# A change to a kernel

A Trainium2 kernel in Tile for eight cores. Each change is traced through the code before it is run; then its result is given, and at the end why.

## The kernel

This version passes the check below. Parts that the changes do not touch are left out, as marked.

~~~python
import numpy as np
import ml_dtypes
import concourse.bass as bass
from concourse import mybir
AF = mybir.ActivationFunctionType
ALU = mybir.AluOpType
AX = mybir.AxisListType
BF = mybir.dt.bfloat16
F16 = mybir.dt.float16
F32 = mybir.dt.float32
N = 1354
T = 170
H = 85
R8 = 8
NP = T * R8
D = 256
E = 8
FF = 1024
CAP = 271
GROUPS = [list(range(8))]
def input_shard_spec():
    ax = ("core_a", "core_b", "hbm")
    return {
        "L0_ffn_wq": (None, ax),
        "L0_ffn_wk": (None, ax),
        "L0_ffn_wv": (None, ax),
        "L0_ffn_bq": (ax,),
        "L0_ffn_bk": (ax,),
    }
def kernel(tc, ins, outs):
    nc = tc.nc
    out = outs[0]
    V, S, G, PE, SY = nc.vector, nc.scalar, nc.gpsimd, nc.tensor, nc.sync
# ... lines 34 to 37 left out
    def st(shape, dt, name):
        return sb.tile(shape, dt, name=name)
    def pm(shape, dt=F32):
        return pp.tile(shape, dt, name="m", tag="m", bufs=mbufs[0])
    def pc(shape, dt=F32):
        return pp.tile(shape, dt, name="c", tag="c", bufs=cbufs[0])
    def sync_dep(a, b):
        tc.add_manual_dep(a.ins, b.ins.name,
                          mybir.DependencyInfo(mybir.DependencyClass.Sync, mybir.DependencyReason.DATA),
                          reason="order")
    CT, CI, CS, CL = 128, 213, 597, 597 + E * T
    CW = CL + 64
    c16 = np.zeros((128, CW), np.float16)
    c16[:, 0:128] = np.eye(128)
    c16[:85, CT:CT + 85] = np.triu(np.ones((85, 85)))
    c16[:, CI:CI + 384] = np.arange(1, 385)[None, :]
    for e in range(8):
        c16[e, CS + e * T:CS + (e + 1) * T] = 1.0
        c16[:, CL + e * 8:CL + e * 8 + e] = 1.0
    cst_d = nc.inline_tensor(c16, name="cst16")
    pid = SY.partition_id()
    vpid = V.partition_id()
    base = SY.snap(pid * T)
    off6 = nc.s_assert_within(SY.snap(pid * T + 164 - ((pid + 1) // 8) * 6), 0, 1348,
                              skip_runtime_bounds_check_because="164 + 170 * pid, and 1348 for the last core")
    def load_rows(dst, src):
        a = SY.dma_start(out=dst[:, 0, :], in_=src[bass.ds(base, H), :])
        SY.dma_start(out=dst[0:79, 1, :], in_=src[bass.ds(base + H, 79), :])
        SY.dma_start(out=dst[79:85, 1, :], in_=src[bass.ds(off6, 6), :])
    xo = st([H, 2, D], BF, "xo")
    load_rows(xo, ins["x"])
    ad = sb.tile([H, 2, NP], BF, name="ad", tag="big2", bufs=1)
    V.memset(ad[:, :, N:NP], 0.0)
    SY.dma_start(out=ad[:, 0, 0:N], in_=ins["adj"][bass.ds(base, H), :])
    SY.dma_start(out=ad[0:79, 1, 0:N], in_=ins["adj"][bass.ds(base + H, 79), :])
    SY.dma_start(out=ad[79:85, 1, 0:N], in_=ins["adj"][bass.ds(off6, 6), :])
    gw0 = st([H, D], BF, "gw0")
    S.dma_start(out=gw0[:], in_=ins["L0_gnn_W"][:].unsqueeze(0).to_broadcast([H, D]))
    cst = st([128, CW], F16, "cst")
    S.dma_start(out=cst[:], in_=cst_d[:])
    ident = cst[:, 0:128]
    tri_ = cst[0:85, CT:CT + 85]
    iota = cst[0:85, CI:CI + 384]
    idb = st([128, 128], BF, "idb")
    V.tensor_copy(idb[:], ident)
    ltr = st([128, 8], F32, "ltr")
    def col2(name, src):
        t = st([128, 2], BF, name)
        S.dma_start(out=t[:], in_=src.rearrange("(k p) -> p k", p=128))
        return t, st([128, 2], F32, name + "f")
    g1c_, g1c = col2("g1c", ins["L0_ffn_ln1_g"][:])
    b1c_, b1c = col2("b1c", ins["L0_ffn_ln1_b"][:])
# ... lines 90 to 104 left out
    won = st([128, 2, D], BF, "won")
    bvc = st([128, 2], BF, "bvc")
    bor = st([1, D], BF, "bor")
    SY.dma_start(out=wog[:], in_=ins["L0_ffn_wo"].rearrange("(q g) n -> q g n", g=2))
    SY.dma_start(out=won[:], in_=ins["L0_ffn_wo"].rearrange("(k p) n -> p k n", p=128))
    SY.dma_start(out=bvc[:], in_=ins["L0_ffn_bv"].rearrange("(k p) -> p k", p=128))
    SY.dma_start(out=bor[:], in_=ins["L0_ffn_bo"][:].unsqueeze(0))
    rw0 = st([128, 2, 8], BF, "rw0")
    rb0 = st([1, 8], BF, "rb0")
    rw1 = st([128, 2, 8], BF, "rw1")
    rb1 = st([1, 8], BF, "rb1")
    eb1 = st([128, FF], BF, "eb1")
    G.memset(eb1[:], 0.0)
    eb2 = st([128, D], BF, "eb2")
    G.memset(eb2[:], 0.0)
    fb1 = st([128, FF], BF, "fb1")
    G.memset(fb1[:], 0.0)
    fb2 = st([128, D], BF, "fb2")
    G.memset(fb2[:], 0.0)
    gW = st([128, 2, D], BF, "gW")
    alb = st([128, D], BF, "alb")
    arb = st([128, D], BF, "arb")
    g2r = st([H, D], BF, "g2r")
    b2r = st([H, D], BF, "b2r")
    def late_loads():
        return [
            (g2r[:], ins["L0_ffn_ln2_g"][:].unsqueeze(0).to_broadcast([H, D])),
            (b2r[:], ins["L0_ffn_ln2_b"][:].unsqueeze(0).to_broadcast([H, D])),
            (rw0[:], ins["L0_ffn_router_w"].rearrange("(k p) n -> p k n", p=128)),
            (rb0[:], ins["L0_ffn_router_b"][:].unsqueeze(0)),
            (eb1[0:8], ins["L0_ffn_b1"][:]),
            (eb2[0:8], ins["L0_ffn_b2"][:]),
            (gW[:], ins["L1_gnn_W"].rearrange("(k p) n -> p k n", p=128)),
            (alb[:], ins["L1_gnn_attn_l"].rearrange("n o -> (n o)").unsqueeze(0).to_broadcast([128, D])),
            (arb[:], ins["L1_gnn_attn_r"].rearrange("n o -> (n o)").unsqueeze(0).to_broadcast([128, D])),
            (rw1[:], ins["L1_ffn_Wg"].rearrange("(k p) n -> p k n", p=128)),
            (rb1[:], ins["L1_ffn_bg"][:].unsqueeze(0)),
            (fb1[0:8], ins["L1_ffn_b1"][:]),
            (fb2[0:8], ins["L1_ffn_b2"][:]),
        ]
# ... lines 145 to 147 left out
    V.memset(onesf[:], 1.0)
    onesq = st([128, 128], F16, "onesq")
    V.memset(onesq[:], 1.0)
    mhalf = st([128, 4], F32, "mhalf")
    V.memset(mhalf[:], -0.5)
    warm = st([1, 4], F32, "warm")
    V.memset(warm[:], 0.0)
    w1 = [[sb.tile([128, 2, FF], BF, name=f"w1_0_{e}", tag=f"wsh{e}", bufs=1) for e in range(E)],
          [st([128, 2, FF], BF, f"w1_1_{e}") for e in range(E)]]
    w2 = [[st([128, 8, D], BF, f"w2_0_{e}") for e in range(E)], [None] * E]
    wnames = [("L0_ffn_w1", "L0_ffn_w2"), ("L1_ffn_W1", "L1_ffn_W2")]
    chain = []
    def weight_dma(dst, src, after=None):
        d = SY.dma_start(out=dst, in_=src)
        if after is not None and not chain:
            sync_dep(d, after)
        if len(chain) >= 4:
            sync_dep(d, chain[-4])
        chain.append(d)
        return d
    def load_w1(l, e, after=None):
        src = ins[wnames[l][0]][e].rearrange("(k p) f -> p k f", p=128)
        for k in range(2):
            weight_dma(w1[l][e][:, k], src[:, k], after)
    def load_w2(l, e, after=None):
        src = ins[wnames[l][1]][e].rearrange("(f p) d -> p f d", p=128)
        for k in range(2):
            weight_dma(w2[l][e][:, 4 * k:4 * k + 4], src[:, 4 * k:4 * k + 4], after)
    def ln_stats(src, tag, eps_mul=1.0, eps_add=1e-5):
        mv = st([H, 2, 2], F32, "mv" + tag)
        for h in range(2):
            bs = st([H, 6], F32, f"bs{tag}{h}")
            V.bn_stats(bs[:], src[:, h, :])
            V.bn_aggr(mv[:, h, :], bs[:])
        ve = st([H, 2], F32, "ve" + tag)
        V.tensor_scalar(out=ve[:], in0=mv[:, :, 1], scalar1=eps_mul, scalar2=eps_add, op0=ALU.mult, op1=ALU.add)
        rs = st([H, 2], F32, "rs" + tag)
        G.tensor_tensor(out=rs[:], in0=ve[:], in1=mhalf[0:H, 0:2], op=ALU.pow)
        return mv, rs
    def normalize(dst, src, mv, rs):
        for h in range(2):
            i_ = V.tensor_scalar(out=dst[:, h, :], in0=src[:, h, :], scalar1=mv[:, h, 0:1], scalar2=rs[:, h:h + 1],
                                 op0=ALU.subtract, op1=ALU.mult)
        return i_
    def to_cols(z, tag, gc=None, bc=None):
        zt = st([128, 2, T], F16, "zt" + tag)
        p = pm([128, 2, 1024], F16)
        for k in range(2):
            for h in range(2):
                PE.transpose(p[:, k, h * 128:h * 128 + H], z[:, h, k * 128:(k + 1) * 128], ident[0:H, 0:H])
        if gc is None:
            V.tensor_copy(zt[:].rearrange("p k (h f) -> p k h f", h=2),
                          p[:, :, 0:256].rearrange("p k (h f) -> p k h f", h=2)[:, :, :, 0:H])
        else:
            for k in range(2):
                V.tensor_scalar(out=zt[:, k, :].rearrange("p (h f) -> p h f", h=2),
                                in0=p[:, k, 0:256].rearrange("p (h f) -> p h f", h=2)[:, :, 0:H], scalar1=gc[:, k:k + 1], scalar2=bc[:, k:k + 1],
                                op0=ALU.mult, op1=ALU.add)
        return zt
# ... lines 207 to 209 left out
    war = st([128, 2, 2, 128], F16, "war")
    def gnn_prep(after):
        first = G.tensor_copy(wax[:, :, 0:D], gW[:])
        sync_dep(first, after)
        for k in range(2):
            for i, ab in enumerate((alb, arb)):
                d_ = G.tensor_tensor(out=junk[:], in0=gW[:, k, :], in1=ab[:], op=ALU.mult)
                sync_dep(d_, first)
                S.activation(junk[:], junk[:], AF.Copy, accum_out=wa[:, k, i:i + 1])
        G.tensor_copy(wax[:, :, D:D + 2], wa[:])
        for k in range(2):
            for i in range(2):
                G.tensor_copy(war[:, k, i, :], wa[:, k, i:i + 1].to_broadcast([128, 128]))
    qa = sb.tile([128, NP], F16, name="qa", tag="qa", bufs=1)
    ka = sb.tile([128, NP], F16, name="ka", tag="ka", bufs=1)
    va = st([128, 11, 80], F16, "va")
    G.memset(va[:], 1.0)
    G.memset(va[:, 10, :], 0.0)
    G.memset(va[0:74, 10, 32:80], 1.0)
    G.memset(bqk[32:33, 1:2], 1.0)
    selb = st([128, E * T], BF, "selb")
    G.tensor_copy(selb[:], cst[:, CS:CS + E * T])
    ptl = [st([128, 384], F16, f"ptl{i}") for i in range(2)]
    for i in range(2):
        G.memset(ptl[i][:], 0.0)
    mvx, rsx = ln_stats(xo, "x")
    xn = st([H, 2, D], F16, "xn")
    normalize(xn, xo, mvx, rsx)
    xw = st([H, 2, D], F16, "xw")
    V.tensor_tensor(out=xw[:], in0=xn[:], in1=gw0[:].unsqueeze(1).to_broadcast([H, 2, D]), op=ALU.mult)
    xall = sb.tile([H, R8, 2, D], F16, name="xall", tag="gat", bufs=1)
    with tc.collective(replica_groups=GROUPS, shared_outs=[xall[:]], sems=1) as cc:
        inc = cc.remote_dma_broadcast_einops(xall[:], xw[:], remote_sem=cc.sems[0], repeat="R p h f -> S p R h f")
        cc.wait_inc(cc.sems[0], inc, acquire=[xall[:]])
    adjT = st([H, 16, T], BF, "adjT")
    for g in range(4):
        p = pp.tile([128, 4, 256], BF, name="m", tag="m", bufs=mbufs[0])
# ... lines 247 to 253 left out
            V.tensor_copy(a_dst, a_src)
        else:
            S.activation(a_dst, a_src, AF.Copy)
    x1 = sb.tile([H, 2, D], F32, name="x1", tag="r0", bufs=1)
    for h in range(2):
        p = pc([H, D])
        for jt in range(16):
            PE.matmul(p[:], adjT[:, jt, h * H:(h + 1) * H], xall[:, jt // 2, jt % 2, :], start=jt == 0, stop=jt == 15)
        V.tensor_tensor(out=x1[:, h, :], in0=p[:], in1=xo[:, h, :], op=ALU.add)
    EPS = 1e-5
    mv1, rs1 = ln_stats(x1, "1", 1.0 + EPS, EPS * EPS)
    z1 = st([H, 2, D], F16, "z1")
    zn1 = normalize(z1, x1, mv1, rs1)
    for (a_, b_) in ((g1c, g1c_), (b1c, b1c_)):
        sync_dep(S.activation(a_[:], b_[:], AF.Copy), zn1)
    hnT = to_cols(z1, "1", g1c, b1c)
    hall = sb.tile([128, 2, NP], F16, name="hall", tag="big", bufs=1)
    with tc.collective(replica_groups=GROUPS, shared_outs=[hall[:]], sems=1) as cc:
        o_ = hall[:].rearrange("p k (h r f) -> p k h r f", h=2, r=8)
        i_ = hnT[:].rearrange("p k (h f) -> p k h f", h=2)
        incs = 0
        for k in range(2):
            incs += cc.remote_dma_broadcast_einops(o_[:, k], i_[:, k], remote_sem=cc.sems[0],
                                                   repeat="R p h f -> S p h R f")
        cc.wait_inc(cc.sems[0], incs, acquire=[hall[:]])
    ve1 = st([H, 2], F32, "ve1r")
    V.tensor_scalar(out=ve1[:], in0=mv1[:, :, 1], scalar1=EPS, scalar2=None, op0=ALU.add)
    rr1 = st([H, 2], F32, "rr1")
    G.tensor_tensor(out=rr1[:], in0=ve1[:], in1=mhalf[0:H, 0:2], op=ALU.pow)
    hres = sb.tile([H, 2, D], F32, name="hres", tag="r1", bufs=1)
    normalize(hres, x1, mv1, rr1)
    sc = 1.0 / np.sqrt(32.0)
    sync_dep(S.activation(bqkf[:], bqk[:], AF.Copy), zn1)
    bqs = st([128, 1], F32, "bqs")
    sync_dep(S.activation(bqs[:], bqk[:, 0:1], AF.Copy, scale=float(sc)), zn1)
    first_qk = None
    for h in range(2):
        for (w_, dst) in ((wq2, qa), (wk2, ka)):
# ... lines 292 to 301 left out
            else:
                V.tensor_scalar(out=ka[:, cols].rearrange("p (c n) -> p c n", c=2), in0=p[:, :, 0:340],
                                scalar1=bqkf[:, 1:2], scalar2=None, op0=ALU.add)
    pv = pc([128, 11, 32])
    for t in range(11):
        n = 128 if t < 10 else 74
        for k in range(2):
            PE.matmul(pv[0:n, t, :], hall[:, k, t * 128:t * 128 + n], wv[:, k, :], start=k == 0, stop=k == 1)
    S.activation(va[:, 0:10, 0:32], pv[:, 0:10, :], AF.Copy)
    S.activation(va[0:74, 10, 0:32], pv[0:74, 10, :], AF.Copy)
    for e in range(E):
        load_w1(0, e, first_qk)
    for (d_, s_) in late_loads():
        weight_dma(d_, s_)
    for e in range(E):
        load_w2(0, e)
    pools[1].__exit__(None, None, None)
    pools[1] = tc.psum_pool(name="pa", bufs=1)
    pa_ = pools[1].__enter__()
    QC = [(0, 384), (384, 384), (768, 384), (1152, 208)]
    mx = st([128, 11, 4], F32, "mx")
    mx16 = st([128, 11], F16, "mx16")
    ctxs = sb.tile([48, 2, 680], F32, name="ctxs", tag="big2", bufs=1)
    sums = st([128, 2, H], F32, "sums")
    ctxg = st([128, 2, 2, H], F32, "ctxg")
    last = []
    pend_rows = []
    def score_steps(c):
        q0, qn = QC[c]
        tiles = [(t, min(128, q0 + qn - t * 128)) for t in range(q0 // 128, -(-(q0 + qn) // 128))]
        def unit(t, n, u):
            w = 340 if u < 3 else 334
            p = pa_.tile([128, 512], F32, name="sm", tag="sm", bufs=3)
            PE.matmul(p[0:n, 0:w], qa[64:128, t * 128:t * 128 + n], ka[64:128, u * 340:u * 340 + w],
                      start=True, stop=True)
            last.append(p)
            V.reduce_max(mx[0:n, t, u:u + 1], p[0:n, 0:w], axis=AX.X)
            if u == 3:
                V.reduce_max(mx16[0:n, t:t + 1], mx[0:n, t, :], axis=AX.X)
        def row(t, n, j):
            p = last[-1]
            m = min(64, n - 64 * j)
            PE.matmul(p[0:80, 352:352 + m], mx16[64 * j:64 * j + m, t:t + 1].to_broadcast([m, 80]),
                      ident[64 * j:64 * j + m, 64 * j:64 * j + m], start=True, stop=True)
            c0 = t * 128 + 64 * j
            S.activation(qa[32:33, c0:c0 + m], p[32:33, 352:352 + m], AF.Copy, scale=-1.0)
        steps = []
        for (t, n) in tiles:
            for u in range(4):
                steps.append(lambda t=t, n=n, u=u: unit(t, n, u))
                if u in (1, 2) and pend_rows:
                    steps.append(lambda a=pend_rows.pop(0): row(*a))
            pend_rows.extend([(t, n, 0), (t, n, 1)])
        while pend_rows:
            steps.append(lambda a=pend_rows.pop(0): row(*a))
        return steps
    def attend_steps(c):
        q0, qn = QC[c]
        box = {}
        def sim(kt):
            n = 128 if kt < 10 else 74
            p = pa_.tile([128, 512], F32, name="st", tag="st", bufs=3)
            PE.matmul(p[0:n, 0:qn], ka[0:64, kt * 128:kt * 128 + n], qa[0:64, q0:q0 + qn], start=True, stop=True)
            box[kt] = sb.tile([128, 384], F16, name="pt", tag="pt", bufs=5) if kt < 10 else ptl[c % 2]
            S.activation(box[kt][0:n, 0:qn], p[0:n, 0:qn], AF.Exp)
        def pvm(kt):
            if kt == 0:
                box["acc"] = pa_.tile([128, 2, 512], F32, name="acc", tag="acc", bufs=1)
            for j in range(2):
                PE.matmul(box["acc"][0:80, j, 0:qn], va[64 * j:64 * j + 64, kt, :], box[kt][64 * j:64 * j + 64, 0:qn],
                          start=kt == 0, stop=kt == 10)
            if kt == 10:
                f = ctxs[:].rearrange("p h n -> p (h n)")[:, q0:q0 + qn]
                S.activation(f, box["acc"][0:48, 0, 0:qn], AF.Copy)
                V.tensor_tensor(out=f, in0=f, in1=box["acc"][0:48, 1, 0:qn], op=ALU.add)
        steps = []
        for kt in range(11):
            steps.append(lambda kt=kt: sim(kt))
            if kt >= 2:
                steps.append(lambda kt=kt: pvm(kt - 2))
        for kt in (9, 10):
            steps.append(lambda kt=kt: pvm(kt))
        return steps
    def interleave(a, b):
        done = 0
        for i, f in enumerate(a):
            f()
            want = (i + 1) * len(b) // len(a)
            while done < want:
                b[done]()
                done += 1
        for f in b[done:]:
            f()
    xa = st([H, 2, D], F32, "xa")
    ctxn = st([128, 2, 2, H], F16, "ctxn")
    rsum = st([128, 2, H], F32, "rsum")
    def send_ctx(h):
        cs = ctxs[:, h, :].rearrange("p (s f) -> p s f", s=8)
        with tc.collective(replica_groups=GROUPS, shared_outs=[sums[:, h, :], ctxg[:, h]], sems=1) as cc:
            i1 = cc.remote_dma_broadcast_einops(ctxg[:, h], cs[0:32], remote_sem=cc.sems[0],
                                                rearrange="R (p g) S f -> S (R p) g f", sizes={"g": 2})
            i2 = cc.remote_dma_broadcast_einops(sums[:, h, :], cs[32:48], remote_sem=cc.sems[0],
                                                rearrange="R p S f -> S (R p) f")
            cc.wait_inc(cc.sems[0], i1 + i2, acquire=[sums[:, h, :], ctxg[:, h]])
    boe = st([1, D], F16, "boe")
    def after_attn(h):
        V.reciprocal(rsum[:, h, :], sums[:, h, :])
        V.tensor_tensor(out=ctxn[:, h], in0=ctxg[:, h], in1=rsum[:, h, :].unsqueeze(1).to_broadcast([128, 2, H]),
                        op=ALU.mult)
        p = pc([H, D])
        for g in range(2):
            PE.matmul(p[:], ctxn[:, h, g, :], wog[:, g, :], start=g == 0, stop=False)
        PE.matmul(p[:], ones16[:, 0:H], boe[:], start=False, stop=True)
        V.tensor_tensor(out=xa[:, h, :], in0=p[:], in1=hres[:, h, :], op=ALU.add)
    for f in score_steps(0):
        f()
    interleave(attend_steps(0), score_steps(1))
    interleave(attend_steps(1), score_steps(2))
    interleave(attend_steps(2), score_steps(3))
    for f in attend_steps(3):
        f()
    send_ctx(0)
    send_ctx(1)
    pools[1].__exit__(None, None, None)
    pools[1] = tc.psum_pool(name="pb", bufs=1)
    pp = pools[1].__enter__()
    mbufs[0], cbufs[0] = 1, 3
    pb = pc([1, D])
    for k in range(2):
        PE.matmul(pb[:], bvc[:, k:k + 1], won[:, k, :], start=k == 0, stop=k == 1)
    V.tensor_tensor(out=boe[:], in0=pb[:], in1=bor[:], op=ALU.add)
    for h in range(2):
        after_attn(h)
    mv2, rs2 = ln_stats(xa, "2")
    z2 = st([H, 2, D], F16, "z2")
    normalize(z2, xa, mv2, rs2)
    h2 = st([128, 2, D], F16, "h2")
    G.memset(h2[64:128], 0.0)
    for h in range(2):
        V.tensor_tensor(out=h2[0:H, h], in0=z2[:, h], in1=g2r[:], op=ALU.mult)
        V.tensor_tensor(out=h2[0:H, h], in0=h2[0:H, h], in1=b2r[:], op=ALU.add)
    h2T = to_cols(h2[0:H], "2")
    xr = st([H, 2, D], F32, "xr")
    xra = G.tensor_tensor(out=xr[:], in0=x1[:], in1=xa[:], op=ALU.add)
    def router(hT, rw, rb, tag):
        lg = st([H, 2, 8], F32, "lg" + tag)
        top = st([H, 2, 8], F32, "top" + tag)
        p = pc([H, 2, 8])
        for h in range(2):
            for k in range(2):
                PE.matmul(p[:, h, :], hT[:, k, h * H:(h + 1) * H], rw[:, k, :], start=k == 0, stop=False)
            PE.matmul(p[:, h, :], ones16[:, 0:H], rb[:], start=False, stop=True)
        V.tensor_copy(lg[:], p[:])
        mk = st([H, 2, 8], F16, "mk" + tag)
        for h in range(2):
            V.max(top[:, h, :], lg[:, h, :])
            V.tensor_scalar(out=mk[:, h, :], in0=lg[:, h, :], scalar1=top[:, h, 1:2], scalar2=None, op0=ALU.is_ge)
        return lg, top, mk
    V.tensor_copy(ltr[:], cst[:, CL:CL + 64].rearrange("p (a r) -> p a r", a=8)[:, bass.ds(vpid, 1), :]
                  .rearrange("p o r -> p (o r)"))
    lg0, top0, mk0 = router(h2T, rw0, rb0, "0")
    pcn = pc([128, 8])
    for h in range(2):
        PE.matmul(pcn[:], onesq[0:H, :], mk0[:, h, :], start=h == 0, stop=h == 1)
    cnt = st([128, 8], F32, "cnt")
    V.tensor_copy(cnt[:], pcn[:])
    cal = st([128, 8, 8], F32, "cal")
    with tc.collective(replica_groups=GROUPS, shared_outs=[cal[:]], sems=1) as cc:
        inc = cc.remote_dma_broadcast_einops(cal[:], cnt[:], remote_sem=cc.sems[0], repeat="R p e -> S p R e")
        cc.wait_inc(cc.sems[0], inc, acquire=[cal[:]])
    pcu = pc([H, 2, 8])
    PE.matmul(pcu[:, 0, :], tri_, mk0[:, 0, :], start=True, stop=True)
# ... lines 474 to 476 left out
    V.tensor_tensor(out=cm[:], in0=cal[:], in1=ltr[:].unsqueeze(2).to_broadcast([128, 8, 8]), op=ALU.mult)
# ... lines 478 to 480 left out
    V.tensor_tensor(out=pos[:], in0=pcu[:], in1=bse[0:H].unsqueeze(1).to_broadcast([H, 2, 8]), op=ALU.add)
    keep = st([H, 2, 8], F32, "keep")
    V.scalar_tensor_tensor(out=keep[:], in0=pos[:], scalar=CAP + 0.5, in1=mk0[:], op0=ALU.is_lt, op1=ALU.mult)
    scr = st([H, 2, 8], F32, "scr")
    V.tensor_tensor(out=scr[:], in0=keep[:], in1=iota[:, 0:8].unsqueeze(1).to_broadcast([H, 2, 8]), op=ALU.mult)
# ... lines 486 to 489 left out
        V.scalar_tensor_tensor(out=oh[:, h, :], in0=scr[:, h, :], scalar=best[:, h:h + 1], in1=keep[:, h, :],
                               op0=ALU.is_equal, op1=ALU.mult)
    perm = sb.tile([128, 8, 2, T], BF, name="perm", tag="big2", bufs=1)
    G.memset(perm[64:128], 0.0)
    WHY = "counts of at most 170 tokens and their running sums"
    def sparse_moe(l, z, mk, choices, act, eb1_, eb2_, res, dst, after_first):
# ... lines 496 to 502 left out
        inc = st([128, 8], F32, "inc" + tg)
        ct = st([128, 8], F32, "ct" + tg)
        ci = st([1, 16], mybir.dt.int32, "ci" + tg)
        V.tensor_scalar(out=nf[:, 0, :], in0=pq[:], scalar1=1.0, scalar2=None, op0=ALU.max)
        V.tensor_copy(ct[:], pq[:])
        V.tensor_tensor_scan(out=inc[:], data0=onesf[:], data1=ct[:], initial=0.0, op0=ALU.mult, op1=ALU.add)
        V.tensor_tensor(out=nf[:, 1, :], in0=inc[:], in1=ct[:], op=ALU.subtract)
        V.tensor_copy(ci[:], nf[0:1].rearrange("p a e -> p (a e)"))
        _, vn = nc.values_load_multi_w_load_instructions(ci[0:1, 0:8], engines=[mybir.EngineType.PE, mybir.EngineType.Activation],
                                                         min_val=1, max_val=T, skip_runtime_bounds_check_because=WHY)
        _, vo = nc.values_load_multi_w_load_instructions(ci[0:1, 8:16], engines=[mybir.EngineType.DVE],
                                                         min_val=0, max_val=340, skip_runtime_bounds_check_because=WHY)
# ... lines 515 to 521 left out
        def dyn(i):
            for m_ in moves:
                if m_.ins.engine == i.ins.engine:
                    tc.add_manual_dep(i.ins, m_.ins.name,
                                      mybir.DependencyInfo(mybir.DependencyClass.NoSync, mybir.DependencyReason.DATA),
                                      reason="shape")
            return i
# ... lines 529 to 533 left out
        V.tensor_tensor(out=rk[:], in0=pu[:], in1=mk[:], op=ALU.mult)
        pm_ = perm
        xs = sb.tile([128, 8, 2, T], BF, name="xs" + tg, tag="big", bufs=1)
# ... lines 537 to 547 left out
        V.tensor_tensor(out=gp[:], in0=rk[:], in1=nf[0:H, 1, :].unsqueeze(1).to_broadcast([H, 2, 8]), op=ALU.add)
        pw = sb.tile([H, 2, 384], F16, name="pw" + tg, tag="pw", bufs=1)
        for c, (cm_, wt) in enumerate(choices):
# ... lines 551 to 554 left out
            for h in range(2):
# ... lines 556 to 559 left out
                else:
                    t_ = sb.tile([H, tot], F16, name="pwt", tag="pwt", bufs=2)
# ... lines 562 to 568 left out
        pwT = sb.tile([128, 2, 3, H], F16, name="pwT" + tg, tag="pwT", bufs=1)
        for h in range(2):
            V.tensor_copy(pwT[:, h, 0:nst], pt_[:, h, 0:tot].rearrange("p (s f) -> p s f", s=nst)[:, :, 0:H])
        yp = sb.tile([128, 2, 512], F16, name="yp" + tg, tag="yp", bufs=1)
        G.memset(yp[:], 0.0)
        def second(e, he):
            p = pc([128, 2, T])
            for d in range(2):
                PE.matmul(p[:, d, :], eb2_[:, d * 128:(d + 1) * 128], selb[:, e * T:(e + 1) * T],
                          start=True, stop=False)
                for f in range(8):
                    dyn(PE.matmul(p[:, d, :].shape_from_register(srp[e]), w2[l][e][:, f, d * 128:(d + 1) * 128],
                                  he[:, f, :].shape_from_register(srp[e]), start=False, stop=f == 7))
            V.tensor_copy(yp[:, :, bass.ds(vo[e], T)], p[:])
        prev = None
        for e in range(E):
            he = sb.tile([128, 8, T], BF, name="he", tag="he", bufs=2)
            for fp in range(4):
                p = pp.tile([128, 2, T], F32, name="l1", tag="l1", bufs=3)
# ... lines 588 to 594 left out
                dyn(S.activation(he[:, 2 * fp:2 * fp + 2, :].shape_from_register(sra[e]), p[:].shape_from_register(sra[e]), act))
            if prev is not None:
                second(*prev)
            prev = (e, he)
        after_first()
        second(*prev)
        py_ = pm([128, 2, 1024], F16)
        yr = sb.tile([128, 3, D], F16, name="yr" + tg, tag="yr", bufs=1)
        for st_ in range(nst):
            for d in range(2):
                PE.transpose(py_[:, st_ // 2, (st_ % 2) * 256 + d * 128:(st_ % 2) * 256 + (d + 1) * 128],
                             yp[:, d, st_ * 128:(st_ + 1) * 128], ident)
        S.activation(yr[:, 0:2, :].rearrange("p s d -> p (s d)"), py_[:, 0, 0:512], AF.Copy)
        if nst == 3:
            V.tensor_copy(yr[:, 2, :], py_[:, 1, 0:256])
        for h in range(2):
            p = pc([H, D])
            for st_ in range(nst):
                PE.matmul(p[:], pwT[:, h, st_, :], yr[:, st_, :], start=st_ == 0, stop=st_ == nst - 1)
            V.tensor_tensor(out=dst[:, h, :], in0=p[:], in1=res[:, h, :], op=ALU.add)
    gnn_prep(xra)
    def load_l1():
        for e in range(E):
            load_w1(1, e)
        for e in range(E):
            w2[1][e] = sb.tile([128, 8, D], BF, name=f"w2_1_{e}", tag=f"wsh{e}", bufs=1)
            load_w2(1, e)
    x3 = sb.tile([H, 2, D], F32, name="x3", tag="r1", bufs=1)
# ... lines 623 to 648 left out
    gall = sb.tile([H, R8, 2, 260], F16, name="gall", tag="gat", bufs=1)
    a2all = st([128, 8], F32, "a2all")
    with tc.collective(replica_groups=GROUPS, shared_outs=[gall[:], a2all[:]], sems=1) as cc:
        inc = cc.remote_dma_broadcast_einops(a2all[:], a2m[:], remote_sem=cc.sems[0], repeat="R p f -> S p (R f)")
        inc += cc.remote_dma_broadcast_einops(gall[:], hg[:], remote_sem=cc.sems[0], repeat="R p h f -> S p R h f")
        cc.wait_inc(cc.sems[0], inc, acquire=[gall[:], a2all[:]])
    M = st([128, 1], F32, "M")
    V.reduce_max(M[:], a2all[:], axis=AX.X)
    u = st([128, T], F32, "u")
    V.tensor_scalar(out=u[:], in0=a1b[:], scalar1=M[:], scalar2=0.8, op0=ALU.add, op1=ALU.mult)
    uA = st([128, T], F32, "uA")
    V.tensor_scalar(out=uA[:], in0=u[:], scalar1=0.0, scalar2=None, op0=ALU.min)
    uC = st([128, T], F32, "uC")
    V.tensor_scalar(out=uC[:], in0=u[:], scalar1=-1.0, scalar2=0.0, op0=ALU.mult, op1=ALU.min)
# ... lines 663 to 667 left out
    V.tensor_scalar(out=a2d[:], in0=gall[:, :, :, 258].rearrange("p r h -> p (r h)"), scalar1=M[0:H], scalar2=0.0,
                    op0=ALU.subtract, op1=ALU.min)
# ... lines 670 to 673 left out
    PT = sb.tile([H, 16, T], BF, name="PT", tag="big", bufs=1)
    for jt in range(16):
        t1 = sb.tile([H, T], BF, name="t1", tag="t1", bufs=4)
        S.activation(t1[:], Cb[0:H], AF.Copy, scale=Dj[:, jt:jt + 1])
        t2 = sb.tile([H, T], BF, name="t2", tag="t2", bufs=4)
        V.scalar_tensor_tensor(out=t2[:], in0=Ab[0:H], scalar=Bj[:, jt:jt + 1], in1=t1[:], op0=ALU.mult, op1=ALU.max)
        (G if jt % 4 == 3 else V).tensor_tensor(out=PT[:, jt, :], in0=t2[:], in1=adjT[:, jt, :], op=ALU.mult)
    x4 = sb.tile([H, 2, D], F32, name="x4", tag="r0", bufs=1)
# ... lines 682 to 685 left out
    for h in range(2):
        dn = st([H, 1], F32, f"dn{h}")
        V.tensor_scalar(out=dn[:], in0=pg[h][:, 256:257], scalar1=1e-9, scalar2=None, op0=ALU.add)
# ... lines 689 to 691 left out
        V.tensor_scalar(out=v[:], in0=pg[h][:, 0:256], scalar1=rd[:], scalar2=None, op0=ALU.mult)
        vm = st([H, D], F32, f"gvm{h}")
        ev = el = vm
        V.tensor_scalar(out=vm[:], in0=v[:], scalar1=0.0, scalar2=None, op0=ALU.min)
        S.activation(ev[:], vm[:], AF.Exp)
        V.scalar_tensor_tensor(out=el[:], in0=ev[:], scalar=-1.0, in1=v[:], op0=ALU.add, op1=ALU.max)
        V.tensor_tensor(out=x4[:, h, :], in0=el[:], in1=x3[:, h, :], op=ALU.add)
    mv4, rs4 = ln_stats(x4, "4")
    z4 = st([128, 2, D], F16, "z4")
    G.memset(z4[64:128], 0.0)
    normalize(z4[0:H], x4, mv4, rs4)
    h4T = to_cols(z4[0:H], "4")
    lg1, top1, mk1 = router(h4T, rw1, rb1, "1")
    cmb = st([H, 2, 8], F32, "cmb")
    for h in range(2):
        nm = st([H, 1], F32, f"nm{h}")
        V.tensor_scalar(out=nm[:], in0=top1[:, h, 0:1], scalar1=-1.0, scalar2=None, op0=ALU.mult)
        ex = st([H, 8], F32, f"ex{h}")
        S.activation(ex[:], lg1[:, h, :], AF.Exp, bias=nm[:])
        sm = st([H, 1], F32, f"sm{h}")
        V.reduce_sum(sm[:], ex[:], axis=AX.X)
        rp = st([H, 1], F32, f"rp{h}")
        V.reciprocal(rp[:], sm[:])
        V.tensor_scalar(out=cmb[:, h, :], in0=ex[:], scalar1=rp[:], scalar2=None, op0=ALU.mult)
    s1 = st([H, 2, 2, 8], F32, "s1")
    wt1 = st([H, 2, 2], F32, "wt1")
    tw = st([H, 2, 8], F32, "tw")
    V.tensor_tensor(out=s1[:, 0], in0=lg1[:], in1=top1[:, :, 0:1].to_broadcast([H, 2, 8]), op=ALU.is_ge)
    V.tensor_tensor(out=s1[:, 1], in0=mk1[:], in1=s1[:, 0], op=ALU.subtract)
    for c in range(2):
        V.tensor_tensor(out=tw[:], in0=cmb[:], in1=s1[:, c], op=ALU.mult)
        V.reduce_sum(wt1[:, c, :], tw[:], axis=AX.X)
    yo = st([H, 2, D], BF, "yo")
    sparse_moe(1, z4, mk1, [(s1[:, c], wt1[:, c, :]) for c in range(2)], AF.Gelu_apprx_tanh, fb1, fb2, x4, yo, lambda: None)
    yall = sb.tile([H, R8, 2, D], BF, name="yall", tag="gat", bufs=1)
    with tc.collective(replica_groups=GROUPS, shared_outs=[yall[:]], sems=1) as cc:
        inc = cc.remote_dma_broadcast_einops(yall[:], yo[:], remote_sem=cc.sems[0], repeat="R p h f -> S p R h f")
        cc.wait_inc(cc.sems[0], inc, acquire=[yall[:]])
    ya = yall[:].rearrange("p r h f -> p (r h) f")
    SY.dma_start(out=out[0:680, :].rearrange("(t p) d -> p t d", p=H), in_=ya[:, 0:8, :])
    S.dma_start(out=out[680:1275, :].rearrange("(t p) d -> p t d", p=H), in_=ya[:, 8:15, :])
# ... lines 733 to 736 left out
~~~

## The check

Each version is built for the chip and then run in the instruction-level simulator with its race detector on. The run must end, and the outputs must be finite and agree with the reference within bounds. A version can fail by a data race, a semaphore race, a deadlock, NaN or inf, wrong values, a read of memory that it has not written, or a refusal by the build. The simulator fills memory that was never written with NaN and refuses most reads of bytes that still belong to an earlier tile. Tile gives a tile its slot at its first write; tiles of one tag take their slots in the order in which the code first writes them, while other ready work may be reordered; a deadlock over slots is found when the kernel is built.

## Change 1, to the kernel above

~~~diff
--- before.py
+++ after.py
@@ -45,16 +45,18 @@
         tc.add_manual_dep(a.ins, b.ins.name,
                           mybir.DependencyInfo(mybir.DependencyClass.Sync, mybir.DependencyReason.DATA),
                           reason="order")
-    CT, CI, CS, CL = 128, 213, 597, 597 + E * T
+    CT, CI, CL = 128, 213, 597
     CW = CL + 64
     c16 = np.zeros((128, CW), np.float16)
     c16[:, 0:128] = np.eye(128)
+    sel = np.zeros((8, E * T), ml_dtypes.bfloat16)
     c16[:85, CT:CT + 85] = np.triu(np.ones((85, 85)))
     c16[:, CI:CI + 384] = np.arange(1, 385)[None, :]
     for e in range(8):
-        c16[e, CS + e * T:CS + (e + 1) * T] = 1.0
+        sel[e, e * T:(e + 1) * T] = 1.0
         c16[:, CL + e * 8:CL + e * 8 + e] = 1.0
     cst_d = nc.inline_tensor(c16, name="cst16")
+    sel_d = nc.inline_tensor(sel, name="sel")
     pid = SY.partition_id()
     vpid = V.partition_id()
     base = SY.snap(pid * T)
@@ -75,6 +77,8 @@
     S.dma_start(out=gw0[:], in_=ins["L0_gnn_W"][:].unsqueeze(0).to_broadcast([H, D]))
     cst = st([128, CW], F16, "cst")
     S.dma_start(out=cst[:], in_=cst_d[:])
+    sel8 = st([8, E * T], BF, "sel8")
+    S.dma_start(out=sel8[:], in_=sel_d[:])
     ident = cst[:, 0:128]
     tri_ = cst[0:85, CT:CT + 85]
     iota = cst[0:85, CI:CI + 384]
@@ -113,14 +117,15 @@
     rb0 = st([1, 8], BF, "rb0")
     rw1 = st([128, 2, 8], BF, "rw1")
     rb1 = st([1, 8], BF, "rb1")
+    late_tiles = []
     eb1 = st([128, FF], BF, "eb1")
-    G.memset(eb1[:], 0.0)
+    late_tiles.append(eb1)
     eb2 = st([128, D], BF, "eb2")
-    G.memset(eb2[:], 0.0)
+    late_tiles.append(eb2)
     fb1 = st([128, FF], BF, "fb1")
-    G.memset(fb1[:], 0.0)
+    late_tiles.append(fb1)
     fb2 = st([128, D], BF, "fb2")
-    G.memset(fb2[:], 0.0)
+    late_tiles.append(fb2)
     gW = st([128, 2, D], BF, "gW")
     alb = st([128, D], BF, "alb")
     arb = st([128, D], BF, "arb")
@@ -151,7 +156,13 @@
     mhalf = st([128, 4], F32, "mhalf")
     V.memset(mhalf[:], -0.5)
     warm = st([1, 4], F32, "warm")
-    V.memset(warm[:], 0.0)
+    G.scalar_tensor_tensor(out=warm[:], in0=mhalf[0:1], scalar=2.0, in1=mhalf[0:1], op0=ALU.add, op1=ALU.pow)
+    def table(fn, after):
+        sync_dep(S.activation(warm[:], mhalf[0:1], fn), after)
+    pool_later = []
+    def late_pool(i):
+        pool_later.append(i)
+        return i
     w1 = [[sb.tile([128, 2, FF], BF, name=f"w1_0_{e}", tag=f"wsh{e}", bufs=1) for e in range(E)],
           [st([128, 2, FF], BF, f"w1_1_{e}") for e in range(E)]]
     w2 = [[st([128, 8, D], BF, f"w2_0_{e}") for e in range(E)], [None] * E]
@@ -159,10 +170,10 @@
     chain = []
     def weight_dma(dst, src, after=None):
         d = SY.dma_start(out=dst, in_=src)
-        if after is not None and not chain:
+        if after is not None and len(chain) < 3:
             sync_dep(d, after)
-        if len(chain) >= 4:
-            sync_dep(d, chain[-4])
+        if len(chain) >= 3:
+            sync_dep(d, chain[-3])
         chain.append(d)
         return d
     def load_w1(l, e, after=None):
@@ -173,16 +184,14 @@
         src = ins[wnames[l][1]][e].rearrange("(f p) d -> p f d", p=128)
         for k in range(2):
             weight_dma(w2[l][e][:, 4 * k:4 * k + 4], src[:, 4 * k:4 * k + 4], after)
-    def ln_stats(src, tag, eps_mul=1.0, eps_add=1e-5):
+    def ln_stats(src, tag, eps=1e-5):
         mv = st([H, 2, 2], F32, "mv" + tag)
         for h in range(2):
             bs = st([H, 6], F32, f"bs{tag}{h}")
             V.bn_stats(bs[:], src[:, h, :])
             V.bn_aggr(mv[:, h, :], bs[:])
-        ve = st([H, 2], F32, "ve" + tag)
-        V.tensor_scalar(out=ve[:], in0=mv[:, :, 1], scalar1=eps_mul, scalar2=eps_add, op0=ALU.mult, op1=ALU.add)
         rs = st([H, 2], F32, "rs" + tag)
-        G.tensor_tensor(out=rs[:], in0=ve[:], in1=mhalf[0:H, 0:2], op=ALU.pow)
+        G.scalar_tensor_tensor(out=rs[:], in0=mv[:, :, 1], scalar=eps, in1=mhalf[0:H, 0:2], op0=ALU.add, op1=ALU.pow)
         return mv, rs
     def normalize(dst, src, mv, rs):
         for h in range(2):
@@ -223,20 +232,25 @@
     qa = sb.tile([128, NP], F16, name="qa", tag="qa", bufs=1)
     ka = sb.tile([128, NP], F16, name="ka", tag="ka", bufs=1)
     va = st([128, 11, 80], F16, "va")
-    G.memset(va[:], 1.0)
-    G.memset(va[:, 10, :], 0.0)
-    G.memset(va[0:74, 10, 32:80], 1.0)
+    late_pool(G.memset(va[:], 1.0))
+    late_pool(G.memset(va[:, 10, :], 0.0))
+    late_pool(G.memset(va[0:74, 10, 32:80], 1.0))
     G.memset(bqk[32:33, 1:2], 1.0)
     selb = st([128, E * T], BF, "selb")
-    G.tensor_copy(selb[:], cst[:, CS:CS + E * T])
+    late_pool(G.memset(selb[:], 0.0))
+    late_pool(G.tensor_copy(selb[0:8], sel8[:]))
     ptl = [st([128, 384], F16, f"ptl{i}") for i in range(2)]
     for i in range(2):
-        G.memset(ptl[i][:], 0.0)
+        late_pool(G.memset(ptl[i][:], 0.0))
+    for t_ in late_tiles:
+        late_pool(G.memset(t_[:], 0.0))
     mvx, rsx = ln_stats(xo, "x")
     xn = st([H, 2, D], F16, "xn")
     normalize(xn, xo, mvx, rsx)
     xw = st([H, 2, D], F16, "xw")
-    V.tensor_tensor(out=xw[:], in0=xn[:], in1=gw0[:].unsqueeze(1).to_broadcast([H, 2, D]), op=ALU.mult)
+    xwi = V.tensor_tensor(out=xw[:], in0=xn[:], in1=gw0[:].unsqueeze(1).to_broadcast([H, 2, D]), op=ALU.mult)
+    for i_ in pool_later:
+        sync_dep(i_, xwi)
     xall = sb.tile([H, R8, 2, D], F16, name="xall", tag="gat", bufs=1)
     with tc.collective(replica_groups=GROUPS, shared_outs=[xall[:]], sems=1) as cc:
         inc = cc.remote_dma_broadcast_einops(xall[:], xw[:], remote_sem=cc.sems[0], repeat="R p h f -> S p R h f")
@@ -254,6 +268,9 @@
             V.tensor_copy(a_dst, a_src)
         else:
             S.activation(a_dst, a_src, AF.Copy)
+    for _ in range(10):
+        p = pc([128, 512])
+        sync_dep(PE.matmul(p[:], onesq[:], cst[:, 0:512], start=True, stop=True), xwi)
     x1 = sb.tile([H, 2, D], F32, name="x1", tag="r0", bufs=1)
     for h in range(2):
         p = pc([H, D])
@@ -261,11 +278,11 @@
             PE.matmul(p[:], adjT[:, jt, h * H:(h + 1) * H], xall[:, jt // 2, jt % 2, :], start=jt == 0, stop=jt == 15)
         V.tensor_tensor(out=x1[:, h, :], in0=p[:], in1=xo[:, h, :], op=ALU.add)
     EPS = 1e-5
-    mv1, rs1 = ln_stats(x1, "1", 1.0 + EPS, EPS * EPS)
+    mv1, rs1 = ln_stats(x1, "1", EPS * EPS / (1.0 + EPS))
     z1 = st([H, 2, D], F16, "z1")
     zn1 = normalize(z1, x1, mv1, rs1)
-    for (a_, b_) in ((g1c, g1c_), (b1c, b1c_)):
-        sync_dep(S.activation(a_[:], b_[:], AF.Copy), zn1)
+    sync_dep(S.activation(g1c[:], g1c_[:], AF.Copy, scale=float((1.0 + EPS) ** -0.5)), zn1)
+    sync_dep(S.activation(b1c[:], b1c_[:], AF.Copy), zn1)
     hnT = to_cols(z1, "1", g1c, b1c)
     hall = sb.tile([128, 2, NP], F16, name="hall", tag="big", bufs=1)
     with tc.collective(replica_groups=GROUPS, shared_outs=[hall[:]], sems=1) as cc:
@@ -276,10 +293,13 @@
             incs += cc.remote_dma_broadcast_einops(o_[:, k], i_[:, k], remote_sem=cc.sems[0],
                                                    repeat="R p h f -> S p h R f")
         cc.wait_inc(cc.sems[0], incs, acquire=[hall[:]])
-    ve1 = st([H, 2], F32, "ve1r")
-    V.tensor_scalar(out=ve1[:], in0=mv1[:, :, 1], scalar1=EPS, scalar2=None, op0=ALU.add)
+    boe = st([1, D], F16, "boe")
+    pb = pc([1, D])
+    for k in range(2):
+        sync_dep(PE.matmul(pb[:], bvc[:, k:k + 1], won[:, k, :], start=k == 0, stop=k == 1), zn1)
+    sync_dep(V.tensor_tensor(out=boe[:], in0=pb[:], in1=bor[:], op=ALU.add), zn1)
     rr1 = st([H, 2], F32, "rr1")
-    G.tensor_tensor(out=rr1[:], in0=ve1[:], in1=mhalf[0:H, 0:2], op=ALU.pow)
+    G.scalar_tensor_tensor(out=rr1[:], in0=mv1[:, :, 1], scalar=EPS, in1=mhalf[0:H, 0:2], op0=ALU.add, op1=ALU.pow)
     hres = sb.tile([H, 2, D], F32, name="hres", tag="r1", bufs=1)
     normalize(hres, x1, mv1, rr1)
     sc = 1.0 / np.sqrt(32.0)
@@ -309,12 +329,13 @@
             PE.matmul(pv[0:n, t, :], hall[:, k, t * 128:t * 128 + n], wv[:, k, :], start=k == 0, stop=k == 1)
     S.activation(va[:, 0:10, 0:32], pv[:, 0:10, :], AF.Copy)
     S.activation(va[0:74, 10, 0:32], pv[0:74, 10, :], AF.Copy)
+    for (d_, s_) in late_loads():
+        weight_dma(d_, s_, first_qk)
     for e in range(E):
-        load_w1(0, e, first_qk)
-    for (d_, s_) in late_loads():
-        weight_dma(d_, s_)
+        load_w1(0, e)
     for e in range(E):
         load_w2(0, e)
+    gnn_prep(first_qk)
     pools[1].__exit__(None, None, None)
     pools[1] = tc.psum_pool(name="pa", bufs=1)
     pa_ = pools[1].__enter__()
@@ -324,8 +345,7 @@
     ctxs = sb.tile([48, 2, 680], F32, name="ctxs", tag="big2", bufs=1)
     sums = st([128, 2, H], F32, "sums")
     ctxg = st([128, 2, 2, H], F32, "ctxg")
-    last = []
-    pend_rows = []
+    last, last_ctx = [], []
     def score_steps(c):
         q0, qn = QC[c]
         tiles = [(t, min(128, q0 + qn - t * 128)) for t in range(q0 // 128, -(-(q0 + qn) // 128))]
@@ -345,16 +365,8 @@
                       ident[64 * j:64 * j + m, 64 * j:64 * j + m], start=True, stop=True)
             c0 = t * 128 + 64 * j
             S.activation(qa[32:33, c0:c0 + m], p[32:33, 352:352 + m], AF.Copy, scale=-1.0)
-        steps = []
-        for (t, n) in tiles:
-            for u in range(4):
-                steps.append(lambda t=t, n=n, u=u: unit(t, n, u))
-                if u in (1, 2) and pend_rows:
-                    steps.append(lambda a=pend_rows.pop(0): row(*a))
-            pend_rows.extend([(t, n, 0), (t, n, 1)])
-        while pend_rows:
-            steps.append(lambda a=pend_rows.pop(0): row(*a))
-        return steps
+        return [(t, n, [lambda t=t, n=n, u=u: unit(t, n, u) for u in range(4)],
+                 [lambda t=t, n=n, j=j: row(t, n, j) for j in range(2)]) for (t, n) in tiles]
     def attend_steps(c):
         q0, qn = QC[c]
         box = {}
@@ -373,76 +385,75 @@
             if kt == 10:
                 f = ctxs[:].rearrange("p h n -> p (h n)")[:, q0:q0 + qn]
                 S.activation(f, box["acc"][0:48, 0, 0:qn], AF.Copy)
-                V.tensor_tensor(out=f, in0=f, in1=box["acc"][0:48, 1, 0:qn], op=ALU.add)
-        steps = []
+                last_ctx[:] = [V.tensor_tensor(out=f, in0=f, in1=box["acc"][0:48, 1, 0:qn], op=ALU.add)]
+        return sim, pvm
+    TU, TS = 0.46, {384: 0.42, 208: 0.26}
+    events = []
+    clock, ready = 0.0, []
+    def filler():
+        p = pa_.tile([128, 512], F32, name="st", tag="st", bufs=3)
+        PE.matmul(p[:], ka[0:64, 0:128], qa[0:64, 0:512], start=True, stop=True)
+    for c in range(4):
+        for (t, n, units, rows) in score_steps(c):
+            for f in units:
+                events.append((clock, f))
+                if c == 0:
+                    events.append((clock + 0.01, filler))
+                clock += TU
+            for f in rows:
+                events.append((clock + 0.35, f))
+        ready.append(clock + 1.2)
+    t0 = 0.0
+    for c in range(4):
+        sim, pvm = attend_steps(c)
+        t0 = max(t0, ready[c])
+        dt_ = TS[QC[c][1]]
         for kt in range(11):
-            steps.append(lambda kt=kt: sim(kt))
-            if kt >= 2:
-                steps.append(lambda kt=kt: pvm(kt - 2))
-        for kt in (9, 10):
-            steps.append(lambda kt=kt: pvm(kt))
-        return steps
-    def interleave(a, b):
-        done = 0
-        for i, f in enumerate(a):
-            f()
-            want = (i + 1) * len(b) // len(a)
-            while done < want:
-                b[done]()
-                done += 1
-        for f in b[done:]:
-            f()
+            events.append((t0 + dt_ * kt, lambda kt=kt, f=sim: f(kt)))
+            events.append((t0 + dt_ * (kt + 2) + 0.1, lambda kt=kt, f=pvm: f(kt)))
+        t0 += dt_ * 11
+    events.sort(key=lambda e: e[0])
     xa = st([H, 2, D], F32, "xa")
     ctxn = st([128, 2, 2, H], F16, "ctxn")
-    rsum = st([128, 2, H], F32, "rsum")
-    def send_ctx(h):
-        cs = ctxs[:, h, :].rearrange("p (s f) -> p s f", s=8)
-        with tc.collective(replica_groups=GROUPS, shared_outs=[sums[:, h, :], ctxg[:, h]], sems=1) as cc:
-            i1 = cc.remote_dma_broadcast_einops(ctxg[:, h], cs[0:32], remote_sem=cc.sems[0],
-                                                rearrange="R (p g) S f -> S (R p) g f", sizes={"g": 2})
-            i2 = cc.remote_dma_broadcast_einops(sums[:, h, :], cs[32:48], remote_sem=cc.sems[0],
-                                                rearrange="R p S f -> S (R p) f")
-            cc.wait_inc(cc.sems[0], i1 + i2, acquire=[sums[:, h, :], ctxg[:, h]])
-    boe = st([1, D], F16, "boe")
+    def send_ctx():
+        with tc.collective(replica_groups=GROUPS, shared_outs=[sums[:], ctxg[:]], sems=1) as cc:
+            inc = 0
+            for h in range(2):
+                cs = ctxs[:, h, :].rearrange("p (s f) -> p s f", s=8)
+                inc += cc.remote_dma_broadcast_einops(ctxg[:, h], cs[0:32], remote_sem=cc.sems[0],
+                                                      rearrange="R (p g) S f -> S (R p) g f", sizes={"g": 2})
+                inc += cc.remote_dma_broadcast_einops(sums[:, h, :], cs[32:48], remote_sem=cc.sems[0],
+                                                      rearrange="R p S f -> S (R p) f")
+            cc.wait_inc(cc.sems[0], inc, acquire=[sums[:], ctxg[:]])
     def after_attn(h):
-        V.reciprocal(rsum[:, h, :], sums[:, h, :])
-        V.tensor_tensor(out=ctxn[:, h], in0=ctxg[:, h], in1=rsum[:, h, :].unsqueeze(1).to_broadcast([128, 2, H]),
-                        op=ALU.mult)
+        V.tensor_tensor(out=ctxn[:, h], in0=ctxg[:, h], in1=sums[:, h, :].unsqueeze(1).to_broadcast([128, 2, H]),
+                        op=ALU.divide)
         p = pc([H, D])
         for g in range(2):
             PE.matmul(p[:], ctxn[:, h, g, :], wog[:, g, :], start=g == 0, stop=False)
         PE.matmul(p[:], ones16[:, 0:H], boe[:], start=False, stop=True)
         V.tensor_tensor(out=xa[:, h, :], in0=p[:], in1=hres[:, h, :], op=ALU.add)
-    for f in score_steps(0):
+    for (_, f) in events:
         f()
-    interleave(attend_steps(0), score_steps(1))
-    interleave(attend_steps(1), score_steps(2))
-    interleave(attend_steps(2), score_steps(3))
-    for f in attend_steps(3):
-        f()
-    send_ctx(0)
-    send_ctx(1)
+    table(AF.Gelu, last_ctx[0])
+    send_ctx()
     pools[1].__exit__(None, None, None)
     pools[1] = tc.psum_pool(name="pb", bufs=1)
     pp = pools[1].__enter__()
     mbufs[0], cbufs[0] = 1, 3
-    pb = pc([1, D])
-    for k in range(2):
-        PE.matmul(pb[:], bvc[:, k:k + 1], won[:, k, :], start=k == 0, stop=k == 1)
-    V.tensor_tensor(out=boe[:], in0=pb[:], in1=bor[:], op=ALU.add)
     for h in range(2):
         after_attn(h)
     mv2, rs2 = ln_stats(xa, "2")
     z2 = st([H, 2, D], F16, "z2")
     normalize(z2, xa, mv2, rs2)
     h2 = st([128, 2, D], F16, "h2")
-    G.memset(h2[64:128], 0.0)
+    sync_dep(G.memset(h2[64:128], 0.0), first_qk)
     for h in range(2):
         V.tensor_tensor(out=h2[0:H, h], in0=z2[:, h], in1=g2r[:], op=ALU.mult)
         V.tensor_tensor(out=h2[0:H, h], in0=h2[0:H, h], in1=b2r[:], op=ALU.add)
     h2T = to_cols(h2[0:H], "2")
     xr = st([H, 2, D], F32, "xr")
-    xra = G.tensor_tensor(out=xr[:], in0=x1[:], in1=xa[:], op=ALU.add)
+    G.tensor_tensor(out=xr[:], in0=x1[:], in1=xa[:], op=ALU.add)
     def router(hT, rw, rb, tag):
         lg = st([H, 2, 8], F32, "lg" + tag)
         top = st([H, 2, 8], F32, "top" + tag)
@@ -451,11 +462,12 @@
             for k in range(2):
                 PE.matmul(p[:, h, :], hT[:, k, h * H:(h + 1) * H], rw[:, k, :], start=k == 0, stop=False)
             PE.matmul(p[:, h, :], ones16[:, 0:H], rb[:], start=False, stop=True)
-        V.tensor_copy(lg[:], p[:])
         mk = st([H, 2, 8], F16, "mk" + tag)
         for h in range(2):
-            V.max(top[:, h, :], lg[:, h, :])
-            V.tensor_scalar(out=mk[:, h, :], in0=lg[:, h, :], scalar1=top[:, h, 1:2], scalar2=None, op0=ALU.is_ge)
+            V.max(top[:, h, :], p[:, h, :])
+            V.tensor_scalar(out=mk[:, h, :], in0=p[:, h, :], scalar1=top[:, h, 1:2], scalar2=None, op0=ALU.is_ge)
+        if tag == "1":
+            V.tensor_copy(lg[:], p[:])
         return lg, top, mk
     V.tensor_copy(ltr[:], cst[:, CL:CL + 64].rearrange("p (a r) -> p a r", a=8)[:, bass.ds(vpid, 1), :]
                   .rearrange("p o r -> p (o r)"))
@@ -579,7 +591,7 @@
                 for f in range(8):
                     dyn(PE.matmul(p[:, d, :].shape_from_register(srp[e]), w2[l][e][:, f, d * 128:(d + 1) * 128],
                                   he[:, f, :].shape_from_register(srp[e]), start=False, stop=f == 7))
-            V.tensor_copy(yp[:, :, bass.ds(vo[e], T)], p[:])
+            return V.tensor_copy(yp[:, :, bass.ds(vo[e], T)], p[:])
         prev = None
         for e in range(E):
             he = sb.tile([128, 8, T], BF, name="he", tag="he", bufs=2)
@@ -597,7 +609,9 @@
                 second(*prev)
             prev = (e, he)
         after_first()
-        second(*prev)
+        last_copy = second(*prev)
+        if l == 0:
+            table(AF.Exp, last_copy)
         py_ = pm([128, 2, 1024], F16)
         yr = sb.tile([128, 3, D], F16, name="yr" + tg, tag="yr", bufs=1)
         for st_ in range(nst):
@@ -612,7 +626,6 @@
             for st_ in range(nst):
                 PE.matmul(p[:], pwT[:, h, st_, :], yr[:, st_, :], start=st_ == 0, stop=st_ == nst - 1)
             V.tensor_tensor(out=dst[:, h, :], in0=p[:], in1=res[:, h, :], op=ALU.add)
-    gnn_prep(xra)
     def load_l1():
         for e in range(E):
             load_w1(1, e)
@@ -698,7 +711,7 @@
         V.tensor_tensor(out=x4[:, h, :], in0=el[:], in1=x3[:, h, :], op=ALU.add)
     mv4, rs4 = ln_stats(x4, "4")
     z4 = st([128, 2, D], F16, "z4")
-    G.memset(z4[64:128], 0.0)
+    sync_dep(G.memset(z4[64:128], 0.0), first_qk)
     normalize(z4[0:H], x4, mv4, rs4)
     h4T = to_cols(z4[0:H], "4")
     lg1, top1, mk1 = router(h4T, rw1, rb1, "1")
@@ -707,12 +720,13 @@
         nm = st([H, 1], F32, f"nm{h}")
         V.tensor_scalar(out=nm[:], in0=top1[:, h, 0:1], scalar1=-1.0, scalar2=None, op0=ALU.mult)
         ex = st([H, 8], F32, f"ex{h}")
-        S.activation(ex[:], lg1[:, h, :], AF.Exp, bias=nm[:])
+        exi = S.activation(ex[:], lg1[:, h, :], AF.Exp, bias=nm[:])
         sm = st([H, 1], F32, f"sm{h}")
         V.reduce_sum(sm[:], ex[:], axis=AX.X)
         rp = st([H, 1], F32, f"rp{h}")
         V.reciprocal(rp[:], sm[:])
         V.tensor_scalar(out=cmb[:, h, :], in0=ex[:], scalar1=rp[:], scalar2=None, op0=ALU.mult)
+    table(AF.Gelu_apprx_tanh, exi)
     s1 = st([H, 2, 2, 8], F32, "s1")
     wt1 = st([H, 2, 2], F32, "wt1")
     tw = st([H, 2, 8], F32, "tw")
~~~

### Trace

1. The hunks, in order.
 - Constants: CS leaves `c16`. CL becomes 597, CW 661. A bf16 `sel` goes to DRAM and is loaded into `sel8` [8, 1360].
 - `eb1`, `eb2`, `fb1`, `fb2` memsets move to the `late_pool` group.
 - `warm` is written on GpSimd; `table()` is new.
 - The weight chain gets depth 3.
 - `ln_stats` uses one GpSimd `scalar_tensor_tensor`.
 - Pool memsets and the `selb` copy wait on `xwi`.
 - Ten extra matmuls use tag "c".
 - LN1's scale is split; `boe` is computed early.
 - `late_loads` goes before `load_w1`; `gnn_prep(first_qk)` moves up.
 - Attention becomes a sorted event list, with `filler` on tag "st".
 - The two `send_ctx` collectives become one; division replaces reciprocal.
 - The router reads PSUM; `lg` is copied only for tag "1".
 - Three `table` calls; `h2` and `z4` memsets wait on `first_qk`.

2. Constants. `ident` is 0:128, `tri_` 128:213, `iota` 213:597, and the rank table 597:661, which ends at CW. `ltr` reads `CL:CL + 64`, so it follows the move. `sel[e, e*170:(e+1)*170]` ends at 1360. `selb` is first zeroed on all 128 partitions and then `selb[0:8]` is copied, so `second` reads the same values as before. `sel8` adds 2720 bytes per partition and `cst` loses 1360 × 2 = 2720; with `rsum` and the `ve` tiles gone, space does not grow.

3. Can `sync_dep(i_, xwi)` close a cycle, since the memsets stand earlier in the code than `xwi`? `xwi` needs `xn` and `gw0`; `xn` needs `rsx`, a GpSimd op on `mv` and `mhalf`. None of these reads `va`, `selb`, `ptl` or the late tiles. Each of those has its own name and so no contended slot. The GpSimd stream can therefore take `rsx` first and the memsets after, as ready work may be reordered. The memsets still precede, in code, the late DMAs `eb1[0:8]` and the `va` activations, so the tracked write order remains.

4. `G.scalar_tensor_tensor(out=rs, in0=mv[:, :, 1], scalar=eps, in1=mhalf, add, pow)` gives (var + eps)^-0.5. All operands are SBUF, fp32, and on 85 partitions. The passing code already runs pow on GpSimd and this instruction on VectorE; the Trainium skill does not say whether GpSimd refuses this form, which leaves a small build risk. For LN1, the old value is ((1+E)var + E²)^-0.5 = (1+E)^-0.5 (var + E²/(1+E))^-0.5. The new `rs1` holds the second factor and `g1c` takes `scale=(1+EPS)**-0.5`. In the printed lines `z1` goes only into `to_cols(z1, "1", g1c, b1c)`, so the product is equal. `rr1` computes the same (var + EPS)^-0.5.

5. Ten matmuls: `onesq` [128,128] and `cst[:, 0:512]`, both fully written (memset and whole-tile DMA), N = 512, 2 KiB, one bank. Tag "c" tiles are first written in code order: ten of these, then the two `x1` tiles, then `pb`, then `pv`. None of the ten has a reader, so each releases after its matmul. The matmuls wait on `xwi`, an ancestor of `xall`, so no cycle forms.

6. `boe`: `bvc`, `won` and `bor` are loaded near the top, before this use. `pb` is one bank of tag "c" with a VectorE reader. The edges point to `zn1`, which is earlier. `boe` is now defined before `after_attn` reads it.

7. Weight chain. `late_loads` DMAs 0, 1, 2 wait on `first_qk`; DMA 3 waits on `chain[-3]` = DMA 0, and so on. All edges point backwards. `w2_1_e` still reuses `wsh{e}` in the same order relative to `w1_0_e`. `gnn_prep(first_qk)` follows `late_loads`, so `gW`, `alb`, `arb` have DMA writers before its reads. Its `junk` reuse is tracked: multiply, activation, multiply.

8. Event times for scores. Each tile is 4 units × 0.46 = 1.84. Chunk 0: clock ends at 5.52, ready 6.72. Chunk 1: 11.04, ready 12.24. Chunk 2: 16.56, ready 17.76. Chunk 3 has t = 9 and 10 (n = 128, 80): 20.24, ready 21.44. Rows run at tile end + 0.35, after unit 0 of the next tile (at +0) and before its unit 1 (at +0.46). So `last[-1]` is that unit 0 tile, and for t = 10 its own unit 3 tile. `mx16` column t is written by unit 3 before both rows. For t = 10, j = 1, m = 16, within the 80 rows written.

9. Both rows now share one "sm" tile, where, except for the last tile of a chunk, they used to have two. Does j = 1 overwrite columns 352:416 before the activation of j = 0 reads them? It is the same tile, so the write-after-read is tracked. The unit matmul uses array rows 64–127 and row j = 0 uses rows 0–63, in one bank; the Trainium skill (PSUM) says different row tiles collide there. Between them lies `V.reduce_max(mx[0:n, t, u:u + 1], p[0:n, 0:w])` on the same bank, and Tile serialises two engines on a bank. The row matmul thus waits for a read that waited for the unit. Between j = 0 and j = 1 the ScalarE read does the same. `start=True` clears bits, not data, so nothing is lost. The tile's last access precedes the next "sm" allocation in code, so three slots suffice.

10. Attention times. t0: 6.72; max(11.34, 12.24) = 12.24; max(16.86, 17.76) = 17.76; max(21.44, 22.38) = 22.38. Rows of chunk c end 0.85 before ready, so `qa[32]` is written before `sim` reads it. `acc` has one slot: chunk 2's `pvm(10)` is at 17.76 + 5.04 + 0.1 = 22.90, and chunk 3's `pvm(0)` at 22.38 + 0.52 + 0.1 = 23.00. The evacuation is inside `pvm(10)`, so the new `acc` follows it in code. Earlier chunks: 11.86 before 13.18, and 17.38 before 18.70. Does rounding at 22.90 matter? Chunk 3's `sim(2)` and chunk 2's `pvm(10)` touch different tiles (a "pt" tile and `ptl[0]`), so either order works. "pt" holds at most about three or four live tiles against five. `box`, `sim`, `pvm` and `kt` are bound per chunk by defaults and closures.

11. `filler`: 12 calls, all in chunk 0, reading `ka[0:64, 0:128]` and `qa[0:64, 0:512]`. Is `qa[32]` written before the first call at 0.01? The old readers met it only after `row`. The `qa` writer is among the lines left out. The printed `ka` twin writes all partitions (`ka[:, cols]`), and `bqs` is prepared on all 128, which fits a full `qa` write; it is not proved by a printed line. The result is never read, and N = 512 fits a bank. The later write to `qa[32:33]` waits on the reads by tracking. Banks in `pa`: sm 3 + st 3 + acc 2 = 8.

12. `send_ctx`: four broadcasts on one semaphore, one wait on the sum, all outputs in `shared_outs` and acquired. All `ctxs` writes precede it in code. `sums` fills 8 × 16 = 128 partitions, so the divisor is fully written. Division on VectorE has all inputs in SBUF at partition 0.

13. Router: `V.max` and `tensor_scalar` take one PSUM tensor each; `top` is SBUF. For tag "0" `lg` is never written. The printed layer-0 path uses `mk0`, `keep`, `scr`, `best`, `oh`, with no `lg0`; the sparse_moe call for layer 0 is left out. For tag "1" the copy precedes the Exp and `is_ge` reads.

14. `table`: `mhalf[0:1]` and `warm` are both [1, 4]; the function values at -0.5 are finite. `last_ctx[0]` is set by chunk 3's `pvm(10)` before the call; `last_copy` is the value `second` returns, and `exi` the last Exp. All edges point backwards. The `h2` and `z4` memsets still come before the writes over partitions 64–84.

15. Weighing: no printed line yields a cycle, race or wrong value. The riskiest new access is `filler` on `qa[32]`, closed only as far as `bqs` and the `ka[:, cols]` twin suggest; next are the GpSimd form and the unwritten `lg0`. The shared row tile is closed by the same-bank reads. The forecast is a pass.

Verdict before the run: it passes the check (chance of passing: 82 in 100).

### Result

The version was refused by the build.

~~~text
ValueError: I-175: Engine Pool is invalid for TensorScalarPtr instruction. Must be DVE. A scalar_tensor_tensor runs only on the Vector engine (DVE), and the compiler refuses the program. Use nc.vector.scalar_tensor_tensor
~~~

## Why change 1 failed

Another version passed the same check. Against the failing version (the hunks that bear on the fault; 2 others are left out):

~~~diff
--- before.py
+++ after.py
@@ -156,7 +156,8 @@
     mhalf = st([128, 4], F32, "mhalf")
     V.memset(mhalf[:], -0.5)
     warm = st([1, 4], F32, "warm")
-    G.scalar_tensor_tensor(out=warm[:], in0=mhalf[0:1], scalar=2.0, in1=mhalf[0:1], op0=ALU.add, op1=ALU.pow)
+    V.memset(warm[:], 1.0)
+    G.tensor_tensor(out=warm[:], in0=warm[:], in1=mhalf[0:1], op=ALU.pow)
     def table(fn, after):
         sync_dep(S.activation(warm[:], mhalf[0:1], fn), after)
     pool_later = []
@@ -191,7 +192,8 @@
             V.bn_stats(bs[:], src[:, h, :])
             V.bn_aggr(mv[:, h, :], bs[:])
         rs = st([H, 2], F32, "rs" + tag)
-        G.scalar_tensor_tensor(out=rs[:], in0=mv[:, :, 1], scalar=eps, in1=mhalf[0:H, 0:2], op0=ALU.add, op1=ALU.pow)
+        G.tensor_scalar(out=rs[:], in0=mv[:, :, 1], scalar1=eps, scalar2=None, op0=ALU.add)
+        G.tensor_tensor(out=rs[:], in0=rs[:], in1=mhalf[0:H, 0:2], op=ALU.pow)
         return mv, rs
     def normalize(dst, src, mv, rs):
         for h in range(2):
@@ -299,7 +301,8 @@
         sync_dep(PE.matmul(pb[:], bvc[:, k:k + 1], won[:, k, :], start=k == 0, stop=k == 1), zn1)
     sync_dep(V.tensor_tensor(out=boe[:], in0=pb[:], in1=bor[:], op=ALU.add), zn1)
     rr1 = st([H, 2], F32, "rr1")
-    G.scalar_tensor_tensor(out=rr1[:], in0=mv1[:, :, 1], scalar=EPS, in1=mhalf[0:H, 0:2], op0=ALU.add, op1=ALU.pow)
+    G.tensor_scalar(out=rr1[:], in0=mv1[:, :, 1], scalar1=EPS, scalar2=None, op0=ALU.add)
+    G.tensor_tensor(out=rr1[:], in0=rr1[:], in1=mhalf[0:H, 0:2], op=ALU.pow)
     hres = sb.tile([H, 2, D], F32, name="hres", tag="r1", bufs=1)
     normalize(hres, x1, mv1, rr1)
     sc = 1.0 / np.sqrt(32.0)
~~~

The deciding rule comes from the message, I-175: a `scalar_tensor_tensor` (TensorScalarPtr) runs only on DVE.

Change 1 issues that form on `G`, which is `nc.gpsimd`, at three places:
- `G.scalar_tensor_tensor(out=warm[:], ...)`
- the `rs` line in `ln_stats`, reached by the tags "x", "1", "2" and "4"
- the `rr1` line

In the printed lines that makes six instructions. The message names no line, so which one was met first is not shown; `warm` is likely, as it comes first in the code. The refusal depends on engine and instruction only, so shapes, values, dependencies and event order play no part.

In the printed lines of the earlier passing kernel this form stood only on `V` (`keep`, `oh`, `t2`, `el`). The add of epsilon ran there as `V.tensor_scalar`, and of the two steps GpSimd ran only the pow, as `G.tensor_tensor(..., op=ALU.pow)`.

Hunks 2 and 3 split each fused operation into `G.tensor_scalar` with `ALU.add` and `G.tensor_tensor` with `ALU.pow`. The arithmetic (var + eps)^-0.5 is kept. Hunk 1 does the pow on a `warm` that `V.memset` has filled. Its value changes from (-0.5 + 2)^-0.5 to 1, and no printed line reads it. Every offending instruction is gone, so this is a cure for the refusal printed above.

On a chip. The build refuses this version, so no program exists and nothing reaches a chip.

The trace in hindsight. Step 4 reached the exact line and then let it go. It wrote that "the passing code already runs pow on GpSimd and this instruction on VectorE" and kept only "a small build risk". Legality of `ALU.pow` in a `tensor_tensor` on `G` and legality of `scalar_tensor_tensor` on `V` were combined into a guess about a third pairing that neither shows.

The printed kernel gave a warning: every earlier `scalar_tensor_tensor` is on `V`, while the old `ln_stats` kept a separate add before the pow on `G`.

Step 14 covered `warm` only as a [1, 4] shape, and did not note that its new writer is another site of the same form, beside the `rs` and `rr1` lines of step 4. Step 15 then ranked the `filler` read above the GpSimd form. The recount of event times, slots and banks in steps 8 to 11 holds.

To carry over. When a change fuses two steps into one `scalar_tensor_tensor` on GpSimd, check that exact instruction against that engine: the build accepts it only on the Vector engine, even where its ALU op already runs on GpSimd in a `tensor_tensor`.
